# A change to a kernel

A Trainium2 kernel in raw Bass. Each change is traced through the code before it is run; then its result is given, and at the end why.

## The inputs

From the reference program:

~~~python
kernel_name = 'mk_flamingo_gated_d2_seqx_r8_01f360'
~~~

The reference program's inputs, by name, type and shape:

~~~text
x: float32 [16, 128, 256]
ctx_2048: float32 [16, 128, 256]
mask_Bx1x2048_fk1: float32 [16, 1, 256]
g_xattn: float32 [2]
g_ffn: float32 [2]
L0_xattn_Wq: float32 [128, 128]
L0_xattn_bq: float32 [128]
L0_xattn_Wk: float32 [128, 128]
L0_xattn_bk: float32 [128]
L0_xattn_Wv: float32 [128, 128]
L0_xattn_bv: float32 [128]
L0_ffn_w_r: float32 [256]
L0_ffn_b_r: float32 []
L0_ffn_w1: float32 [256, 1024]
L0_ffn_b1: float32 [1024]
L0_ffn_w2: float32 [1024, 256]
L0_ffn_b2: float32 [256]
L1_xattn_gamma: float32 []
L1_ffn_lut: float32 [16]
L1_ffn_gate_idx: int32 [688, 256]
L1_ffn_up_idx: int32 [688, 256]
L1_ffn_down_idx: int32 [256, 688]
~~~

## The kernel

This version passes the check below. Parts that the changes do not touch are left out, as marked.

~~~python
from contextlib import ExitStack
import numpy as np
import concourse.bass as bass
from concourse import mybir
F32 = mybir.dt.float32
F32R = mybir.dt.float32r
I32 = mybir.dt.int32
U32 = mybir.dt.uint32
ALU = mybir.AluOpType
ACT = mybir.ActivationFunctionType
AX = mybir.AxisListType
B, C, T = 16, 128, 256
NB = 2
NP = B // NB
N = NB * T
# ... lines 16 to 25 left out
        self.H = heads
        self.DH = 128 // heads
        self.HPG = 32 // self.DH
        self.NG = 4
        self.SHIFT = 98 if masked else 96
        self.KE = self.SHIFT + 2 * self.HPG
        self.U = heads * NB
        self.NT = heads // 4
        self.scale = 1.0 / float(np.sqrt(self.DH))
L0 = Layer(16, True)
L1 = Layer(8, False)
NEG0 = NEG / L0.scale
NEG_HI = float(np.round(NEG0 / 2048) * 2048)
NEG_LO = NEG0 - NEG_HI
def lim(count):
    return min(count, NP) if isinstance(count, int) else count
def due(count):
    return not isinstance(count, int) or count > 0
def settle(eng, passed, count=None):
    if not isinstance(count, int):
        eng.sem_inc(passed, 1)
def flamingo_kernel(nc, a, out):
    with ExitStack() as ctx:
        def sb(name, shape, dt=F32):
            return ctx.enter_context(nc.sbuf_tensor(name, shape, dt))
        def ps(name):
            return ctx.enter_context(nc.psum_tensor(name, [128, 512], F32))
        def sem(name):
            return ctx.enter_context(nc.semaphore(name))
# ... lines 55 to 76 left out
        ctx0, ctx1 = sb("ctx0", [128, NB, T]), sb("ctx1", [128, NB, T])
        xn0, xnf0, xn1, xnf1 = (sb(n, [128, NB, T]) for n in ("xn0", "xnf0", "xn1", "xnf1"))
# ... lines 79 to 81 left out
        mv = [sb(f"mv{i}", [128, NB, 2]) for i in range(4)]
        rstd = [sb(f"rstd{i}", [128, NB]) for i in range(4)]
# ... lines 84 to 94 stand in the diff
        KM = [sb(f"KM{i}", [128, L.H, N], F32R) for i, L in enumerate((L0, L1))]
        V = [sb(f"V{i}", [128, 2 * NB, L.H, 32]) for i, L in enumerate((L0, L1))]
        mx = sb("mx", [128, NB, 2, L0.H])
        PR = 8
# ... lines 99 to 104 stand in the diff
        oh = sb("oh", [128, NB, KEEP])
        ohT = sb("ohT", [128, 128])
# ... lines 107 to 122 left out
        ld_w, ld_b, ld_m, ld_i = sem("ld_w"), sem("ld_b"), sem("ld_m"), sem("ld_i")
        ld_in, ld_c1, ld_mb = sem("ld_in"), sem("ld_c1"), sem("ld_mb")
        set_z, set_o = sem("set_z"), sem("set_o")
        s_tg = sem("s_tg")
        lku = sem("lku")
        ln = [sem(f"ln{i}") for i in range(4)]
        xcp = sem("xcp")
# ... lines 130 to 140 stand in the diff
        g_sq, g_in, g_th, g_h = sem("g_sq"), sem("g_in"), sem("g_th"), sem("g_h")
        yp, yc, x2q, x2p, x2c = (sem(n) for n in ("yp", "yc", "x2q", "x2p", "x2c"))
# ... lines 143 to 155 stand in the diff
            if c < 8:
                w = (wg, wu)[c // 4]
                return w[:, :, :].rearrange("p d n -> p (d n)"), (c % 4) * 344, 344
            return wd[:, :, :].rearrange("p o n -> p (o n)"), (c - 8) * 384, 384
        def steps(i, m0=True, e0=True, f0=True, m1=True, f1=True):
            q, r, nx = i - 1, i - 2, i + 1
            if m0:
                yield "load", nx, 0
# ... lines 164 to 170 stand in the diff
                yield "up3", r, 0
            if m1:
# ... lines 173 to 177 left out
            for n in range(L0.U):
                if n in lut_at:
                    yield "lookup", 0, lut_at[n]
                if m0 and n == 4:
                    yield "norm0", nx, 0
                    yield "project0", nx, 0
                if e0:
                    yield "exp0", i, n
                if e0 and n % 4 == 2 and n >= 6:
# ... lines 187 to 190 left out
                    yield "up3", r, 2 + n // 6
                if m1 and 12 <= n < 28:
# ... lines 193 to 205 stand in the diff
                    yield "exp1", q, n
            for n in range(L0.U):
# ... lines 208 to 243 stand in the diff
                yield "resid1", q, 0
            if f0:
                yield "add2", i, 0
        def program(eng, step):
            for i in (-1, 0, 1, 2):
                for name, p, k in steps(i, m0=True, e0=i >= 0, f0=i >= 0, m1=i >= 1, f1=i >= 2):
# ... lines 250 to 256 left out
        def layer(name):
            i = int(name[-1])
            return i, (L0, L1)[i]
        @block.sync
        def _(sp):
            def rows(ap):
                return ap.rearrange("(a d) -> a d", a=1)
            def inputs0(p):
                if due(p):
                    sp.wait_ge(xcp, p)
                settle(sp, passed_sp, p)
                if due(p):
                    sp.wait_ge(s_vp, p)
                settle(sp, passed_sp, p)
# ... lines 271 to 279 stand in the diff
                pair = bass.ds(p * NB, NB)
                sp.dma_start(xin[:, :, :], a["x"][pair].rearrange("b c t -> c b t")).then_inc(ld_in, 16)
                sp.dma_start(ctx0[:, :, :], a["ctx_2048"][pair].rearrange("b c t -> c b t")).then_inc(ld_in, 16)
                sp.dma_start(mrA[:, :, :].rearrange("p b t -> p (b t)"),
                             a["mrow"][bass.ds(p, 1), :].to_broadcast([128, N])).then_inc(ld_in, 16)
                sp.dma_start(mc[:, :], a["mcol"][bass.ds(p, 1)].rearrange("a p k -> (a p) k")).then_inc(ld_in, 16)
            def context1(p):
                if due(4 * p):
                    sp.wait_ge(pl1, 4 * p)
                settle(sp, passed_sp, 4 * p)
                if due(p):
                    sp.wait_ge(v1p, p)
                settle(sp, passed_sp, p)
                sp.dma_start(ctx1[:, :, :], a["ctx_2048"][bass.ds(p * NB, NB)].rearrange("b c t -> c b t")).then_inc(ld_c1, 16)
            def target_mask(p):
                if due(p):
                    sp.wait_ge(om[0], p)
                settle(sp, passed_sp, p)
                sp.dma_start(mrB[:, :, :].rearrange("p b t -> p (b t)"),
                             a["mrow"][bass.ds(p, 1), :].to_broadcast([128, N])).then_inc(ld_mb, 16)
            for dst, src in ((ident, a["ident"]), (wq, a["wqT"]), (wk, a["wkT"]), (wv, a["wvT"]), (bqk, a["bqk"])):
# ... lines 301 to 306 stand in the diff
            sp.dma_start(br[:, :], a["br"].to_broadcast([128, 1])).then_inc(ld_b, 16)
            sp.dma_start(lut[:, :], rows(a["L1_ffn_lut"]).to_broadcast([128, LUT]).bitcast(U32)).then_inc(ld_b, 16)
            sp.dma_start(wg[:, :, :].bitcast(I32), a["gate_i"]).then_inc(ld_i, 16)
            sp.dma_start(wu[:, :, :].bitcast(I32), a["up_i"]).then_inc(ld_i, 16)
# ... lines 311 to 380 stand in the diff
                    target_mask(p)
                elif name == "route":
                    context1(p)
                elif name == "down3":
                    if due(p + 1):
                        sp.wait_ge(x4c, p + 1)
                    settle(sp, passed_sp, p + 1)
# ... lines 388 to 391 left out
        def _(pe):
            def mm(o, l, r, start=True, stop=True):
# ... lines 394 to 400 stand in the diff
                        pe.wait_ge(v1c, p - 1)
                    if due(p):
                        pe.wait_ge(cl[0], p)
# ... lines 404 to 406 left out
                    if due(p + 1):
                        pe.wait_ge(s_qf, p + 1)
                    mm(pa[:, :], wk[:, :], ctx0[:, :, :].rearrange("p b t -> p (b t)")).then_inc(s_kp, 1)
                    if due(p + 1):
                        pe.wait_ge(s_kf, p + 1)
# ... lines 412 to 416 left out
                elif name == "values1":
                    if due(16 * (p + 1)):
                        pe.wait_ge(ld_c1, 16 * (p + 1))
                    if due(lim(p + 2)):
                        pe.wait_ge(cl[0], lim(p + 2))
                    for b in range(NB):
                        for s in range(2):
                            j = 2 * b + s
                            last = nc.tensor.transpose(pa[:, 128 * j:128 * j + 128],
                                                       ctx1[:, b, 128 * s:128 * s + 128], ident[:, :])
# ... lines 427 to 436 stand in the diff
                            if due(L0.U * p):
                                pe.wait_ge(md[0], L0.U * p)
                        else:
                            if due(L0.U * lim(p + 2)):
                                pe.wait_ge(md[0], L0.U * lim(p + 2))
# ... lines 442 to 448 stand in the diff
                                  KM[i][0:L.SHIFT, h, b * T:b * T + T])
                    last.then_inc(mp[i], 1)
                elif name in ("shift0", "shift1"):
                    i, L = layer(name)
                    if due(L.U * (p + 1)):
                        pe.wait_ge(md[i], L.U * (p + 1))
                    if i == 0:
                        if due(p - 1):
                            pe.wait_ge(cl[1], p - 1)
                        if due(p + 1):
                            pe.wait_ge(s_vf, p + 1)
                    else:
                        if due(lim(p + 3)):
                            pe.wait_ge(s_vf, lim(p + 3))
                        if due(p + 1):
                            pe.wait_ge(v1c, p + 1)
                    for b in range(NB):
                        for s in range(2):
                            j = 2 * b + s
                            last = mm(pa[0:L.H, 128 * j:128 * j + 128], mx[:, b, s, 0:L.H], ident[:, :])
                    last.then_inc(cp[i], 1)
# ... lines 470 to 477 stand in the diff
                            if due(L0.U * p):
                                pe.wait_ge(ex[0], L0.U * p)
                        else:
                            if due(L0.U * lim(p + 2)):
                                pe.wait_ge(ex[0], L0.U * lim(p + 2))
# ... lines 483 to 491 left out
                elif name in ("pv0", "pv1"):
# ... lines 493 to 495 left out
                    if k == 0:
                        if due(p + 1):
                            pe.wait_ge((plv, v1c)[i], p + 1)
                        if i == 0:
                            if due(L1.NT * (p - 1)):
                                pe.wait_ge(og[1], L1.NT * (p - 1))
                            if due(L0.NT * p):
                                pe.wait_ge(og[0], L0.NT * p)
                        else:
                            if due(L0.NT * lim(p + 2)):
                                pe.wait_ge(og[0], L0.NT * lim(p + 2))
# ... lines 507 to 561 left out
                elif name == "turn3":
                    if due(8 * (p + 1)):
                        pe.wait_ge(ln[3], 8 * (p + 1))
                    if due(lim(p + 2)):
                        pe.wait_ge(x2c, lim(p + 2))
# ... lines 567 to 590 left out
                                      wd[0:OM[o], o, :], start=o == 0, stop=o == OC - 1)
                    last.then_inc(dnp, 1)
# ... lines 593 to 599 stand in the diff
                    for dst, bank, prod_, done, j in ((qf, pa, s_qp, s_qf, 0), (kf, pa, s_kp, s_kf, 1)):
                        if due(p + 1):
                            act.wait_ge(prod_, p + 1)
                        if due(6 * p):
                            act.wait_ge(pl0, 6 * p)
                        nc.scalar.activation(dst[:, :], bank[:, :], ACT.Identity, bias=bqk[:, j:j + 1]).then_inc(done, 1)
                elif name == "values1":
                    if due(p + 1):
                        act.wait_ge(v1p, p + 1)
                    if due(L1.U // 4 * p):
                        act.wait_ge(pvd[1], L1.U // 4 * p)
                    act.wait_ge(set_z, 5)
                    nc.scalar.copy(V[1][:, :, :, 0:L1.DH],
                                   pa[:, :].rearrange("p (j h d) -> p j h d", j=4, h=L1.H)).then_inc(v1c, 1)
                elif name in ("shift0", "shift1"):
                    i, L = layer(name)
# ... lines 616 to 628 stand in the diff
                    if due(L.U * p + k + 1):
                        act.wait_ge(sc[i], L.U * p + k + 1)
                    if k % 4 == 0:
# ... lines 632 to 634 left out
                        elif i == 0:
                            if due(L1.U // 4 * (p - 1)):
                                act.wait_ge(pvd[1], L1.U // 4 * (p - 1))
                            if due(L0.U // 4 * p):
                                act.wait_ge(pvd[0], L0.U // 4 * p)
                        else:
                            if due(L0.U // 4 * lim(p + 2)):
                                act.wait_ge(pvd[0], L0.U // 4 * lim(p + 2))
# ... lines 643 to 675 left out
        def _(dve):
# ... lines 677 to 697 left out
            def lookup(c):
# ... lines 699 to 705 left out
                m0, m1, m2, m3, t1, t2, t3 = (x[:, 0:n] for x in lk)
# ... lines 707 to 726 left out
            nc.vector.memset(f32(KM[1][:, :, :]), 0.0).then_inc(set_z, 1)
            dve.wait_ge(s_tg, 1)
            nc.vector.tensor_tensor(tgx[:, 0:1], tg[:, 2:3], gts[:, 4:5], ALU.mult).then_inc(s_tg, 1)
            nc.vector.tensor_scalar(tgx[:, 1:2], tg[:, 3:4], 0.5, None, ALU.mult).then_inc(s_tg, 1)
# ... lines 731 to 735 left out
            def step(name, p, k):
# ... lines 737 to 742 left out
                elif name == "norm1":
                    if due(p + 1):
                        dve.wait_ge(x2c, p + 1)
                    if due(4 * p):
                        dve.wait_ge(pl1, 4 * p)
                    norm(2, x2, xn1, p)
                elif name == "norm3":
                    if due(p + 1):
                        dve.wait_ge(xo[1], p + 1)
                    if due(16 * p):
                        dve.wait_ge(stored, 16 * p)
                    norm(3, x3, xnf1, p)
# ... lines 755 to 766 stand in the diff
                        dve.wait_ge(plv, p)
                    nc.vector.tensor_tensor(vf[:, :].rearrange("p (j n) -> p j n", j=4),
                                            pa[:, :].rearrange("p (j n) -> p j n", j=4),
                                            bv[:, :].unsqueeze(1).to_broadcast([128, 4, 128]), ALU.add).then_inc(s_vf, 1)
                elif name in ("max0", "max1"):
                    i, L = layer(name)
                    if due(L.U * p + k + 1):
                        dve.wait_ge(mp[i], L.U * p + k + 1)
                    if k == 0 and i == 0:
                        if due(p - 1):
                            dve.wait_ge(cp[1], p - 1)
                        if due(p):
                            dve.wait_ge(cp[0], p)
# ... lines 780 to 786 stand in the diff
                    i, L = layer(name)
                    if due(p + 1):
                        dve.wait_ge(ch[i], p + 1)
                    nc.vector.scalar_tensor_tensor(out=clo[0:L.H, :], in0=pa[0:L.H, :], scalar=-1.0,
                                                   in1=f32(chi[0:L.H, :]), op0=ALU.mult,
                                                   op1=ALU.subtract).then_inc(cl[i], 1)
                elif name in ("out0", "out1"):
                    i, L = layer(name)
                    if due(L.U // 4 * p + 2 * k + 2):
# ... lines 796 to 819 stand in the diff
                        if due(p + 1):
# ... lines 821 to 826 left out
                        nc.vector.scalar_tensor_tensor(out=flat(x1), in0=Oc[:, :], scalar=tg[:, 0:1], in1=flat(xr0),
                                                       op0=ALU.mult, op1=ALU.add).then_inc(xo[0], 1)
                    else:
                        if due(p + 1):
                            dve.wait_ge(dv[1], p + 1)
                        if due(p):
# ... lines 833 to 838 stand in the diff
                    if due(p):
# ... lines 840 to 847 left out
                    for b in range(NB):
# ... lines 849 to 851 left out
                        nc.vector.tensor_tensor_reduce(prod[:, :], xnf0[:, b, :], wr[:, :], 1.0, 0.0, ALU.mult,
                                                       ALU.add, rs[:, b, 0:1]).then_inc(rt, 1)
                    if due(12 * p + 2):
                        dve.wait_ge(rt, 12 * p + 2)
                    for b in range(NB):
                        nc.vector.tensor_scalar(rs[:, b, 1:2], rs[:, b, 0:1], br[:, 0:1], None, ALU.add).then_inc(rt, 1)
                    if due(12 * p + 4):
                        dve.wait_ge(rt, 12 * p + 4)
                    for b in range(NB):
                        nc.vector.tensor_scalar(sbc[:, b, :], tril[:, :], 0.0, rs[:, b, 1:2], ALU.mult,
                                                ALU.add).then_inc(rt, 1)
# ... lines 863 to 923 left out
                elif name == "down3":
                    if due(p + 1):
                        dve.wait_ge(dnp, p + 1)
                    nc.vector.scalar_tensor_tensor(out=xnf1[:, :, :], in0=pf[:, :].rearrange("p (b t) -> p b t", b=NB),
                                                   scalar=tgx[:, 1:2], in1=x3[:, :, :],
                                                   op0=ALU.mult, op1=ALU.add).then_inc(x4c, 1)
            program(dve, step)
        @block.gpsimd
        def _(pool):
            for i, L in enumerate((L0, L1)):
                nc.gpsimd.memset(V[i][:, :, :, L.DH:32], 0.0).then_inc(set_v, 1)
            nc.gpsimd.memset(mhalf[:, :], -0.5).then_inc(set_v, 1)
            pool.wait_ge(set_v, 3)
            for i, L in enumerate((L0, L1)):
                nc.gpsimd.memset(V[i][:, :, :, L.DH:2 * L.DH], 1.0).then_inc(set_z, 1)
            def split(src, hi, lo, sm, n):
                settle(pool, passed_pool)
                nc.gpsimd.tensor_scalar(hi, src, 1.0, None, ALU.mult).then_inc(sm, 1)
                if due(n):
                    pool.wait_ge(sm, n)
                nc.gpsimd.tensor_tensor(lo, src, f32(hi), ALU.subtract).then_inc(sm, 1)
            def step(name, p, k):
                flat = lambda t: t[:, :, :].rearrange("p b t -> p (b t)")
# ... lines 947 to 950 left out
                    nc.gpsimd.tensor_tensor(rstd[i][:, :], rstd[i][:, :], mhalf[:, :], ALU.pow).then_inc(ln[i], 1)
# ... lines 952 to 969 stand in the diff
                    if due(L0.U // 4 * p):
                        pool.wait_ge(pvd[0], L0.U // 4 * p)
                    nc.gpsimd.tensor_tensor(V[0][:, :, :, 0:L0.DH], vf[:, :].rearrange("p (j h d) -> p j h d", j=4, h=L0.H),
                                            mc[:, :].unsqueeze(2).unsqueeze(3).to_broadcast([128, 4, L0.H, L0.DH]),
                                            ALU.mult).then_inc(plv, 1)
                elif name == "split1":
                    if due(8 * (p + 1)):
# ... lines 977 to 986 stand in the diff
                    if due(p):
                        pool.wait_ge(xo[0], p)
                    settle(pool, passed_pool)
                    nc.gpsimd.tensor_scalar(flat(xr0), flat(xin), 1.0, None, ALU.mult).then_inc(xcp, 1)
                elif name == "resid0":
# ... lines 992 to 995 left out
                    nc.gpsimd.tensor_tensor(Oc[:, :], Oc[:, :], flat(mrB), ALU.mult).then_inc(om[0], 1)
                elif name == "gelu":
# ... lines 998 to 1000 left out
                    nc.gpsimd.tensor_scalar(gz[:, :], gz[:, :], 0.044715, 1.0, ALU.mult, ALU.add).then_inc(g_in, 1)
                    if due(2 * p + 1):
                        pool.wait_ge(g_in, 2 * p + 1)
                    nc.gpsimd.tensor_tensor(gz[:, :], gz[:, :], z[:, :], ALU.mult).then_inc(g_in, 1)
            program(pool, step)
def kernel(**inputs):
# ... lines 1007 to 1012 left out
    laid = {
        "x": v["x"], "ctx_2048": v["ctx_2048"],
        "wqT": v["L0_xattn_Wq"].T, "wkT": v["L0_xattn_Wk"].T, "wvT": v["L0_xattn_Wv"].T,
        "bqk": _np.stack([v["L0_xattn_bq"], v["L0_xattn_bk"]], 1), "L0_xattn_bv": v["L0_xattn_bv"],
        "gts": _np.stack([v["g_xattn"][0], v["g_ffn"][0], v["g_xattn"][1], v["g_ffn"][1],
                          v["L1_xattn_gamma"]]).reshape(1, 5),
        "mrow": v["mask_Bx1x2048_fk1"].reshape(NP, N),
# ... lines 1020 to 1022 left out
        "L0_ffn_w2": v["L0_ffn_w2"], "L0_ffn_b2": v["L0_ffn_b2"],
# ... lines 1024 to 1029 stand in the diff
    nc = _bacc.Bacc("TRN2", target_bir_lowering=False, num_devices=1)
    arrays, aps = {}, {}
    for name, x in laid.items():
        x = _np.ascontiguousarray(x)
        arrays[f"in_{name}"] = x
        aps[name] = nc.dram_tensor(f"in_{name}", x.shape, _mybir.dt.from_np(x.dtype), kind="ExternalInput").ap()
    out = nc.dram_tensor("out", (B, C, T), _mybir.dt.from_np(_np.dtype("float32")), kind="ExternalOutput").ap()
# ... lines 1037 to 1039 left out
~~~

## The check

Each version is built for the chip and then run in the instruction-level simulator with its race detector on. The run must end, and the outputs must be finite and agree with the reference within bounds. A version can fail by a data race, a semaphore race, a deadlock, NaN or inf, wrong values, a read of memory that it has not written, or a refusal by the build. The simulator fills memory that was never written with NaN and refuses most reads of bytes that still belong to an earlier tile.

## Change 1, to the kernel above

~~~diff
--- before.py
+++ after.py
@@ -84,11 +84,11 @@
         qf = sb("qf", [128, N])
         kf = sb("kf", [128, N])
         vf = sb("vf", [128, N])
-        qh, ql, kh, kl = (sb(n, [128, N], F32R) for n in ("qh", "ql", "kh", "kl"))
+        qhl, khl = sb("qhl", [128, 2, N], F32R), sb("khl", [128, 2, N], F32R)
         mrows, srows = sb("mrows", [128, N]), sb("srows", [128, N])
-        ngh = mrows[32:33, :].bitcast(F32R)
-        ngl = mrows[64:65, :].bitcast(F32R)
-        mt = mrows[96:98, :].bitcast(F32R)
+        ng = mrows[0:2, :].bitcast(F32R)
+        mt = mrows[32:34, :].bitcast(F32R)
+        negs = sb("negs", [2, 1])
         chi, clo = srows[0:L0.H, :].bitcast(F32R), srows[32:32 + L0.H, :].bitcast(F32R)
         ones = srows[64:66, :]
         QT = [sb(f"QT{i}", [128, L.NG, N], F32R) for i, L in enumerate((L0, L1))]
@@ -99,6 +99,14 @@
         P = sb("P", [128, PR, 512])
         OG = sb("OG", [128, 2, 512])
         Oc, Dc = sb("Oc", [128, N]), sb("Dc", [128, N])
+        Dn = sb("Dn", [128, 64])
+        def scratch(name, shape):
+            return nc.dram_tensor(name, shape, F32, kind="Internal").ap()
+        q_parts = [scratch(f"q_parts{i}", (2, 128, N)) for i in range(2)]
+        k_parts = [scratch(f"k_parts{i}", (2, 128, N)) for i in range(2)]
+        shifts = [scratch(f"shifts{i}", (L.H, 2, N)) for i, L in enumerate((L0, L1))]
+        outputs = [scratch(f"outputs{i}", (L.H, 32, N)) for i, L in enumerate((L0, L1))]
+        recips = [scratch(f"recips{i}", (L.H, N)) for i, L in enumerate((L0, L1))]
         rs = sb("rs", [128, NB, 4])
         prod = sb("prod", [128, T])
         sbc = sb("sbc", [128, NB, 128])
@@ -130,11 +138,13 @@
         s_qp, s_qf, s_kp, s_kf, s_vp, s_vf = (sem(n) for n in ("s_qp", "s_qf", "s_kp", "s_kf", "s_vp", "s_vf"))
         pl0, pl1, pm, plv = sem("pl0"), sem("pl1"), sem("pm"), sem("plv")
         v1p, v1c = sem("v1p"), sem("v1c")
-        asm = [sem("asm0"), sem("asm1")]
+        qw, kw, qa, ma = ([sem(f"{n}{i}") for i in range(2)] for n in ("qw", "kw", "qa", "ma"))
+        ka = [[sem(f"ka{i}{g}") for g in range(L.HPG)] for i, L in enumerate((L0, L1))]
         mp, md = [sem("mp0"), sem("mp1")], [sem("md0"), sem("md1")]
-        cp, ch, cl, cd = ([sem(f"{n}{i}") for i in range(2)] for n in ("cp", "ch", "cl", "cd"))
+        cp, ch, cl, cw, cd = ([sem(f"{n}{i}") for i in range(2)] for n in ("cp", "ch", "cl", "cw", "cd"))
         sc, ex, pvd, og = ([sem(f"{n}{i}") for i in range(2)] for n in ("sc", "ex", "pvd", "og"))
-        oc = [[sem(f"oc{i}{j}") for j in range(2)] for i in range(2)]
+        ow = [[sem(f"ow{i}{j}") for j in range(2)] for i in range(2)]
+        dr, ocr, rw, dcr = ([sem(f"{n}{i}") for i in range(2)] for n in ("dr", "ocr", "rw", "dcr"))
         rc, dv, om, xo = ([sem(f"{n}{i}") for i in range(2)] for n in ("rc", "dv", "om", "xo"))
         rt, rtp, rr, set_v = sem("rt"), sem("rtp"), sem("rr"), sem("set_v")
         xsp, xsc, hp, hz = sem("xsp"), sem("xsc"), sem("hp"), sem("hz")
@@ -143,13 +153,14 @@
         xtp, xtc, gup, s_th, s_ga, s_h1 = (sem(n) for n in ("xtp", "xtc", "gup", "s_th", "s_ga", "s_h1"))
         passed_sp, passed_dve, passed_pool = sem("passed_sp"), sem("passed_dve"), sem("passed_pool")
         dnp, x4c, stored = sem("dnp"), sem("x4c"), sem("stored")
-        NASM = [3 * L0.NG + 3 * L0.H + 3, 3 * L1.NG + 3 * L1.H]
-        NCD = [2 * L0.H, 2 * L1.H]
         def f32(ap):
             return ap.bitcast(F32)
         block = ctx.enter_context(nc.Block())
         def unit(k):
             return 4 * (k // 8) + k % 4, k // 4 % 2
+        def max_unit(L, k):
+            g, G = k // (2 * L.NG), k // 2 % L.NG
+            return L.HPG * G + g, k % 2, g
         LKC = 19
         LKN = LKC * 12
         def lookup_chunk(c):
@@ -164,7 +175,10 @@
             if m1:
                 yield "norm1", q, 0
                 yield "split1", q, 0
+                yield "store1", q, 0
                 yield "assemble1", q, 0
+                for g in range(L1.HPG):
+                    yield "keys1", q, g
             if f1:
                 yield "norm3", r, 0
                 yield "turn3", r, 0
@@ -193,13 +207,23 @@
                     yield "max1", q, n - 12
                 if f1 and n == 28:
                     yield "down3", r, 0
+                if m0 and n == 16:
+                    yield "store0", nx, 0
                 if m1 and n == 28:
                     yield "shift1", q, 0
+            if m0:
+                yield "assemble0", nx, 0
+                yield "keys0", nx, 0
             if e0:
                 yield "pv0", i, L0.U // 4 - 1
                 yield "out0", i, L0.NT - 1
             if m0:
-                yield "assemble0", nx, 0
+                yield "keys0", nx, 1
+                yield "keys0", nx, 2
+            if e0:
+                yield "gather0", i, 0
+            if m0:
+                yield "keys0", nx, 3
                 yield "values0", nx, 0
             for n in range(6):
                 if m1:
@@ -208,36 +232,41 @@
                 if n in lut_at2:
                     yield "lookup", 0, lut_at2[n]
                 if n == 1 and e0:
+                    yield "invert0", i, 0
+                if n == 4 and e0:
                     yield "resid0", i, 0
-                if n == 1 and m0:
+                if n == 4 and m0:
                     yield "keep0", nx, 0
-                if n == 1 and f0:
+                if n == 4 and f0:
                     yield "route", i, 0
                 if m0:
                     yield "max0", nx, n
-                if m1 and n % 3 == 0 and n < 30:
-                    u = 6 + n // 3
+                if m1 and n % 2 == 0 and n < 20:
+                    u = 6 + n // 2
                     yield "exp1", q, u
                     if u % 4 == 2:
                         yield "pv1", q, (u - 6) // 4
                         if u == 14:
                             yield "out1", q, 0
                 if f0:
-                    if n == 5:
+                    if n == 8:
                         yield "rank", i, 0
-                    if n == 9:
+                    if n == 12:
                         yield "pick", i, 0
-                    if n in (12, 14):
-                        yield "up2", i, (n - 12) // 2
-                    if n == 15:
+                    if n in (14, 16):
+                        yield "up2", i, (n - 14) // 2
+                    if n == 17:
                         yield "gelu", i, 0
-                    if n == 24:
+                    if n == 25:
                         yield "down2", i, 0
-                    if n == 27:
+                    if n == 28:
                         yield "spread", i, 0
-                if n == 28 and m1:
+                if n == 19 and m1:
                     yield "pv1", q, L1.U // 4 - 1
                     yield "out1", q, 1
+                    yield "gather1", q, 0
+                if n == 23 and m1:
+                    yield "invert1", q, 0
             if m0:
                 yield "shift0", nx, 0
             if m1:
@@ -271,9 +300,9 @@
                 if due(p):
                     sp.wait_ge(plv, p)
                 settle(sp, passed_sp, p)
-                if due(3 * p):
-                    sp.wait_ge(pm, 3 * p)
-                settle(sp, passed_sp, 3 * p)
+                if due(2 * p):
+                    sp.wait_ge(pm, 2 * p)
+                settle(sp, passed_sp, 2 * p)
                 if due(6 * p):
                     sp.wait_ge(pl0, 6 * p)
                 settle(sp, passed_sp, 6 * p)
@@ -301,6 +330,7 @@
                 sp.dma_start(dst[:, :], src).then_inc(ld_w, 16)
             sp.dma_start(bv[:, :], rows(a["L0_xattn_bv"]).to_broadcast([128, 128])).then_inc(ld_w, 16)
             sp.dma_start(gts[:, :], a["gts"].to_broadcast([128, 5])).then_inc(ld_w, 16)
+            sp.dma_start(negs[:, :], a["negs"]).then_inc(ld_w, 16)
             sp.dma_start(tril[:, :], a["tril"]).then_inc(ld_b, 16)
             sp.dma_start(iota[:, :], a["iota"].to_broadcast([128, KEEP])).then_inc(ld_b, 16)
             sp.dma_start(wr[:, :], rows(a["L0_ffn_w_r"]).to_broadcast([128, T])).then_inc(ld_b, 16)
@@ -311,70 +341,109 @@
             sp.dma_start(wd[:, :, :].bitcast(I32), a["down_i"]).then_inc(ld_i, 16)
             sp.wait_ge(set_z, 5)
             for L, km in ((L0, KM[0]), (L1, KM[1])):
-                for h in range(L.H):
-                    r = L.SHIFT + 2 * (h % L.HPG)
-                    sp.dma_start(f32(km[r:r + 2, h, :]), ones[:, :]).then_inc(set_o, 16)
+                for g in range(L.HPG):
+                    r = L.SHIFT + 2 * g
+                    sp.dma_start(f32(km[r:r + 2, g::L.HPG, :]),
+                                 ones[:, :].unsqueeze(1).to_broadcast([2, L.NG, N])).then_inc(set_o, 16)
             sp.dma_start(w1[:, :, :], a["L0_ffn_w1"].rearrange("(k p) n -> p k n", p=128)).then_inc(ld_m, 16)
             sp.dma_start(b1[:, :], a["b1c"]).then_inc(ld_m, 16)
             sp.dma_start(w2[:, :, :], a["L0_ffn_w2"].rearrange("(k p) n -> p k n", p=128)).then_inc(ld_m, 16)
             sp.dma_start(b2[:, :], rows(a["L0_ffn_b2"]).to_broadcast([128, T])).then_inc(ld_m, 16)
             def step(name, p, k):
-                if name in ("assemble0", "assemble1"):
-                    i, L = layer(name)
-                    if due((6, 4)[i] * (p + 1)):
-                        sp.wait_ge((pl0, pl1)[i], (6, 4)[i] * (p + 1))
-                    settle(sp, passed_sp, (6, 4)[i] * (p + 1))
+                if name in ("store0", "store1"):
+                    i, L = layer(name)
+                    for half, (src, dst, written, read) in enumerate(((qhl, q_parts, qw, qa), (khl, k_parts, kw, ka))):
+                        done = (6, 4)[i] * p + ((3, 6), (2, 4))[i][half]
+                        sp.wait_ge((pl0, pl1)[i], done)
+                        settle(sp, passed_sp, done)
+                        if half == 0:
+                            if due(p):
+                                sp.wait_ge(qa[i], 48 * p)
+                            settle(sp, passed_sp, p)
+                        else:
+                            for g in range(L.HPG):
+                                if due(p):
+                                    sp.wait_ge(ka[i][g], 48 * p)
+                                settle(sp, passed_sp, p)
+                        sp.dma_start(dst[i].rearrange("j p n -> p j n"), f32(src[:, :, :])).then_inc(written[i], 16)
+                elif name in ("assemble0", "assemble1"):
+                    i, L = layer(name)
+                    sp.wait_ge(qw[i], 16 * (p + 1))
+                    settle(sp, passed_sp, p)
                     if due(L.U * p):
                         sp.wait_ge(sc[i], L.U * p)
-                    settle(sp, passed_sp, L.U * p)
-                    for j, src in enumerate((qh, qh, ql)):
-                        for G in range(L.NG):
-                            sp.dma_start(f32(QT[i][32 * j:32 * j + 32, G, :]),
-                                         f32(src[32 * G:32 * G + 32, :])).then_inc(asm[i], 16)
-                    for j, src in enumerate((kh, kl, kh)):
-                        for h in range(L.H):
-                            r = 32 * j + L.DH * (h % L.HPG)
-                            sp.dma_start(f32(KM[i][r:r + L.DH, h, :]),
-                                         f32(src[L.DH * h:L.DH * h + L.DH, :])).then_inc(asm[i], 16)
+                    settle(sp, passed_sp, p)
+                    q = q_parts[i].rearrange("j (G p) n -> j p G n", G=L.NG)
+                    for j, part in enumerate((0, 0, 1)):
+                        sp.dma_start(f32(QT[i][32 * j:32 * j + 32, :, :]), q[part]).then_inc(qa[i], 16)
                     if i == 0:
-                        if due(3 * (p + 1)):
-                            sp.wait_ge(pm, 3 * (p + 1))
-                        settle(sp, passed_sp, 3 * (p + 1))
+                        sp.wait_ge(pm, 2 * (p + 1))
+                        settle(sp, passed_sp, p)
                         sp.dma_start(f32(QT[0][96:98, :, :]),
-                                     f32(mt[:, :]).unsqueeze(1).to_broadcast([2, L.NG, N])).then_inc(asm[0], 16)
-                        for j, src in enumerate((ngh, ngl)):
-                            sp.dma_start(f32(KM[0][96 + j:97 + j, :, :]),
-                                         f32(src[:, :]).unsqueeze(1).to_broadcast([1, L.H, N])).then_inc(asm[0], 16)
+                                     f32(mt[:, :]).unsqueeze(1).to_broadcast([2, L.NG, N])).then_inc(ma[0], 16)
+                        sp.dma_start(f32(KM[0][96:98, :, :]),
+                                     f32(ng[:, :]).unsqueeze(1).to_broadcast([2, L.H, N])).then_inc(ma[0], 16)
+                    sp.wait_ge(kw[i], 16 * (p + 1))
+                    settle(sp, passed_sp, p)
+                elif name in ("keys0", "keys1"):
+                    i, L = layer(name)
+                    keys = k_parts[i].rearrange("j (G g d) n -> j g d G n", G=L.NG, g=L.HPG)
+                    for j, part in enumerate((0, 1, 0)):
+                        r = 32 * j + L.DH * k
+                        sp.dma_start(f32(KM[i][r:r + L.DH, k::L.HPG, :]), keys[part, k]).then_inc(ka[i][k], 16)
                 elif name in ("shift0", "shift1"):
                     i, L = layer(name)
-                    if due(p + 1):
-                        sp.wait_ge(cl[i], p + 1)
-                    settle(sp, passed_sp, p + 1)
+                    sp.wait_ge(cl[i], p + 1)
+                    settle(sp, passed_sp, p)
+                    if due(p):
+                        sp.wait_ge(cd[i], 16 * p)
+                    settle(sp, passed_sp, p)
                     for j, src in enumerate((chi, clo)):
-                        for h in range(L.H):
-                            r = L.SHIFT + 2 * (h % L.HPG) + j
-                            sp.dma_start(f32(QT[i][r:r + 1, h // L.HPG, :]), f32(src[h:h + 1, :])).then_inc(cd[i], 16)
+                        sp.dma_start(shifts[i][:, j, :], f32(src[0:L.H, :])).then_inc(cw[i], 16)
+                    sp.wait_ge(cw[i], 32 * (p + 1))
+                    settle(sp, passed_sp, p)
+                    sp.dma_start(f32(QT[i][L.SHIFT:L.KE, :, :]),
+                                 shifts[i].rearrange("(G g) j n -> (g j) G n", G=L.NG)).then_inc(cd[i], 16)
                 elif name in ("out0", "out1"):
                     i, L = layer(name)
-                    if due(L.NT * p + k + 1):
-                        sp.wait_ge(og[i], L.NT * p + k + 1)
-                    settle(sp, passed_sp, L.NT * p + k + 1)
-                    if k == 0 and i == 0:
+                    sp.wait_ge(og[i], L.NT * p + k + 1)
+                    settle(sp, passed_sp, p)
+                    if k == 0:
+                        if due(p):
+                            sp.wait_ge(ocr[i], 16 * p)
+                        settle(sp, passed_sp, p)
+                        if due(p):
+                            sp.wait_ge(dr[i], 16 * p)
+                        settle(sp, passed_sp, p)
+                    sp.dma_start(outputs[i][4 * k:4 * k + 4].rearrange("h c n -> (h c) n"),
+                                 OG[:, k % 2, :]).then_inc(ow[i][k % 2], 16)
+                elif name in ("gather0", "gather1"):
+                    i, L = layer(name)
+                    for slot in range(2):
+                        sp.wait_ge(ow[i][slot], 8 * L.NT * (p + 1))
+                        settle(sp, passed_sp, p)
+                    if i == 0:
                         if due(p - 1):
                             sp.wait_ge(xo[1], p - 1)
                         settle(sp, passed_sp, p - 1)
                         if due(p):
                             sp.wait_ge(xo[0], p)
                         settle(sp, passed_sp, p)
-                    if k == 0 and i == 1:
-                        if due(lim(p + 2)):
-                            sp.wait_ge(xo[0], lim(p + 2))
-                        settle(sp, passed_sp, lim(p + 2))
-                    for g in range(4):
-                        r = L.DH * (4 * k + g)
-                        for dst, q in ((Oc, 0), (Dc, L.DH)):
-                            sp.dma_start(dst[r:r + L.DH, :],
-                                         OG[32 * g + q:32 * g + q + L.DH, k % 2, :]).then_inc(oc[i][k % 2], 16)
+                    else:
+                        sp.wait_ge(xo[0], lim(p + 2))
+                        settle(sp, passed_sp, p)
+                    w = L.H * N // 128
+                    sp.dma_start(Dn[:, 0:w], outputs[i][:, L.DH, :].rearrange("h (j n) -> h j n", n=w)).then_inc(dr[i], 16)
+                    sp.dma_start(Oc[:, :], outputs[i][:, 0:L.DH, :]).then_inc(ocr[i], 16)
+                elif name in ("invert0", "invert1"):
+                    i, L = layer(name)
+                    w = L.H * N // 128
+                    sp.wait_ge(rc[i], p + 1)
+                    settle(sp, passed_sp, p)
+                    sp.dma_start(recips[i].rearrange("h (j n) -> h j n", n=w), Dn[:, 0:w]).then_inc(rw[i], 16)
+                    sp.wait_ge(rw[i], 16 * (p + 1))
+                    settle(sp, passed_sp, p)
+                    sp.dma_start(Dc[:, :], recips[i].unsqueeze(1).to_broadcast([L.H, L.DH, N])).then_inc(dcr[i], 16)
                 elif name == "load":
                     inputs0(p)
                 elif name == "keep0":
@@ -394,7 +463,7 @@
                 return nc.tensor.matmul(o, l, r, start=start, stop=stop, skip_group_check=True)
             def step(name, p, k):
                 if name == "project0":
-                    pe.wait_ge(ld_w, 16 * 7)
+                    pe.wait_ge(ld_w, 16 * 8)
                     if due(8 * (p + 1)):
                         pe.wait_ge(ln[0], 8 * (p + 1))
                     if due(p - 1):
@@ -427,10 +496,14 @@
                     last.then_inc(v1p, 1)
                 elif name in ("max0", "max1"):
                     i, L = layer(name)
+                    h, b, g = max_unit(L, k)
+                    if k % (2 * L.NG) == 0:
+                        pe.wait_ge(ka[i][g], 48 * (p + 1))
                     if k == 0:
-                        if due(16 * NASM[i] * (p + 1)):
-                            pe.wait_ge(asm[i], 16 * NASM[i] * (p + 1))
-                        pe.wait_ge(set_o, 16 * (L0.H + L1.H))
+                        pe.wait_ge(qa[i], 48 * (p + 1))
+                        if i == 0:
+                            pe.wait_ge(ma[0], 32 * (p + 1))
+                        pe.wait_ge(set_o, 16 * (L0.HPG + L1.HPG))
                         if i == 0:
                             if due(L1.U * (p - 1)):
                                 pe.wait_ge(md[1], L1.U * (p - 1))
@@ -442,7 +515,6 @@
                     elif k >= 2:
                         if due(L.U * p + k - 1):
                             pe.wait_ge(md[i], L.U * p + k - 1)
-                    h, b = k // 2, k % 2
                     for s in range(2):
                         q0 = b * T + 128 * s
                         last = mm(mxp[k % 2][:, T * s:T * s + T], QT[i][0:L.SHIFT, h // L.HPG, q0:q0 + 128],
@@ -470,8 +542,7 @@
                 elif name in ("exp0", "exp1"):
                     i, L = layer(name)
                     if k == 0:
-                        if due(16 * NCD[i] * (p + 1)):
-                            pe.wait_ge(cd[i], 16 * NCD[i] * (p + 1))
+                        pe.wait_ge(cd[i], 16 * (p + 1))
                         if i == 0:
                             if due(L1.U * (p - 1)):
                                 pe.wait_ge(ex[1], L1.U * (p - 1))
@@ -593,7 +664,7 @@
             program(pe, step)
         @block.scalar
         def _(act):
-            act.wait_ge(ld_w, 16 * 7)
+            act.wait_ge(ld_w, 16 * 8)
             nc.scalar.activation(tg[:, :], gts[:, 0:4], ACT.Tanh).then_inc(s_tg, 1)
             def step(name, p, k):
                 if name == "project0":
@@ -616,13 +687,12 @@
                     if due(p + 1):
                         act.wait_ge(cp[i], p + 1)
                     if i == 0:
-                        if due(16 * NCD[1] * (p - 1)):
-                            act.wait_ge(cd[1], 16 * NCD[1] * (p - 1))
-                        if due(16 * NCD[0] * p):
-                            act.wait_ge(cd[0], 16 * NCD[0] * p)
+                        if due(p - 1):
+                            act.wait_ge(cw[1], 32 * (p - 1))
+                        if due(p):
+                            act.wait_ge(cw[0], 32 * p)
                     else:
-                        if due(16 * NCD[0] * lim(p + 2)):
-                            act.wait_ge(cd[0], 16 * NCD[0] * lim(p + 2))
+                        act.wait_ge(cw[0], 32 * lim(p + 2))
                     nc.scalar.activation(chi[0:L.H, :], pa[0:L.H, :], ACT.Copy, scale=-1.0).then_inc(ch[i], 1)
                 elif name in ("exp0", "exp1"):
                     i, L = layer(name)
@@ -755,12 +825,11 @@
                 elif name == "lookup":
                     lookup(k)
                 elif name == "project0":
-                    if due(16 * NASM[0] * p):
-                        dve.wait_ge(asm[0], 16 * NASM[0] * p)
+                    if due(p):
+                        dve.wait_ge(ma[0], 32 * p)
                     m = mrA[:, :, :].rearrange("p b t -> p (b t)")
                     nc.vector.tensor_scalar(mt[:, :], m[0:2, :], 1.0, None, ALU.mult).then_inc(pm, 1)
-                    nc.vector.tensor_scalar(ngh[:, :], m[0:1, :], -1.0, NEG_HI, ALU.add, ALU.mult).then_inc(pm, 1)
-                    nc.vector.tensor_scalar(ngl[:, :], m[0:1, :], -1.0, NEG_LO, ALU.add, ALU.mult).then_inc(pm, 1)
+                    nc.vector.tensor_scalar(ng[:, :], m[0:2, :], -1.0, negs[:, 0:1], ALU.add, ALU.mult).then_inc(pm, 1)
                     if due(p + 1):
                         dve.wait_ge(s_vp, p + 1)
                     if due(p):
@@ -780,7 +849,7 @@
                     if k == 0 and i == 1:
                         if due(lim(p + 2)):
                             dve.wait_ge(cp[0], lim(p + 2))
-                    h, b = k // 2, k % 2
+                    h, b, _ = max_unit(L, k)
                     nc.vector.tensor_reduce(mx[:, b, :, h], mxp[k % 2][:, :].rearrange("p (s t) -> p s t", s=2),
                                             AX.X, ALU.max).then_inc(md[i], 1)
                 elif name in ("shift0", "shift1"):
@@ -796,24 +865,20 @@
                         dve.wait_ge(pvd[i], L.U // 4 * p + 2 * k + 2)
                     if k >= 2:
                         if due(128 * (2 * p + 1)):
-                            dve.wait_ge(oc[i][k % 2], 128 * (2 * p + 1))
+                            dve.wait_ge(ow[i][k % 2], 16 * (2 * p + 1))
                     elif i == 0:
-                        if due(128 * (p - 1)):
-                            dve.wait_ge(oc[1][k % 2], 128 * (p - 1))
-                        if due(128 * 2 * p):
-                            dve.wait_ge(oc[0][k % 2], 128 * 2 * p)
+                        if due(p - 1):
+                            dve.wait_ge(ow[1][k % 2], 16 * (p - 1))
+                        if due(p):
+                            dve.wait_ge(ow[0][k % 2], 32 * p)
                     else:
                         if due(128 * 2 * lim(p + 2)):
-                            dve.wait_ge(oc[0][k % 2], 128 * 2 * lim(p + 2))
+                            dve.wait_ge(ow[0][k % 2], 32 * lim(p + 2))
                     nc.vector.tensor_copy(OG[:, k % 2, :], pv[:, :]).then_inc(og[i], 1)
                 elif name in ("resid0", "resid1"):
                     i, L = layer(name)
-                    for slot in range(2):
-                        if due(128 * L.NT // 2 * (p + 1)):
-                            dve.wait_ge(oc[i][slot], 128 * L.NT // 2 * (p + 1))
-                    nc.vector.reciprocal(Dc[:, :], Dc[:, :]).then_inc(rc[i], 1)
-                    if due(p + 1):
-                        dve.wait_ge(rc[i], p + 1)
+                    dve.wait_ge(ocr[i], 16 * (p + 1))
+                    dve.wait_ge(dcr[i], 16 * (p + 1))
                     nc.vector.tensor_tensor(Oc[:, :], Oc[:, :], Dc[:, :], ALU.mult).then_inc(dv[i], 1)
                     flat = lambda t: t[:, :, :].rearrange("p b t -> p (b t)")
                     if i == 0:
@@ -833,6 +898,11 @@
                             dve.wait_ge(x4c, p)
                         nc.vector.scalar_tensor_tensor(out=flat(x3), in0=Oc[:, :], scalar=tgx[:, 0:1], in1=flat(x2),
                                                        op0=ALU.mult, op1=ALU.add).then_inc(xo[1], 1)
+                elif name in ("invert0", "invert1"):
+                    i, L = layer(name)
+                    dve.wait_ge(dr[i], 16 * (p + 1))
+                    w = L.H * N // 128
+                    nc.vector.reciprocal(Dn[:, 0:w], Dn[:, 0:w]).then_inc(rc[i], 1)
                 elif name == "route":
                     if due(p + 1):
                         dve.wait_ge(xo[0], p + 1)
@@ -952,18 +1022,19 @@
                 elif name == "project0":
                     if due(64 * (p + 1)):
                         pool.wait_ge(ld_in, 64 * (p + 1))
-                    if due(16 * NASM[0] * p):
-                        pool.wait_ge(asm[0], 16 * NASM[0] * p)
-                    if due(16 * NASM[1] * (p - 1)):
-                        pool.wait_ge(asm[1], 16 * NASM[1] * (p - 1))
+                    for stored_parts in (qw, kw):
+                        if due(p):
+                            pool.wait_ge(stored_parts[0], 16 * p)
+                        if due(p - 1):
+                            pool.wait_ge(stored_parts[1], 16 * (p - 1))
                     m = flat(mrA)
-                    for j, (t, done, hi, lo) in enumerate(((qf, s_qf, qh, ql), (kf, s_kf, kh, kl))):
+                    for j, (t, done, hi, lo) in enumerate(((qf, s_qf, qhl[:, 0, :], qhl[:, 1, :]), (kf, s_kf, khl[:, 0, :], khl[:, 1, :]))):
                         if due(p + 1):
                             pool.wait_ge(done, p + 1)
                         nc.gpsimd.tensor_tensor(t[:, :], t[:, :], m, ALU.mult).then_inc(pl0, 1)
                         if due(6 * p + 3 * j + 1):
                             pool.wait_ge(pl0, 6 * p + 3 * j + 1)
-                        split(t[:, :], hi[:, :], lo[:, :], pl0, 6 * p + 3 * j + 2)
+                        split(t[:, :], hi, lo, pl0, 6 * p + 3 * j + 2)
                 elif name == "values0":
                     if due(p + 1):
                         pool.wait_ge(s_vf, p + 1)
@@ -977,10 +1048,10 @@
                         pool.wait_ge(ln[2], 8 * (p + 1))
                     if due(16 * (p + 1)):
                         pool.wait_ge(ld_c1, 16 * (p + 1))
-                    if due(16 * NASM[0] * lim(p + 2)):
-                        pool.wait_ge(asm[0], 16 * NASM[0] * lim(p + 2))
-                    split(flat(xn1), qh[:, :], ql[:, :], pl1, 4 * p + 1)
-                    split(flat(ctx1), kh[:, :], kl[:, :], pl1, 4 * p + 3)
+                    for stored_parts in (qw, kw):
+                        pool.wait_ge(stored_parts[0], 16 * lim(p + 2))
+                    split(flat(xn1), qhl[:, 0, :], qhl[:, 1, :], pl1, 4 * p + 1)
+                    split(flat(ctx1), khl[:, 0, :], khl[:, 1, :], pl1, 4 * p + 3)
                 elif name == "keep0":
                     if due(8 * (p + 1)):
                         pool.wait_ge(ln[0], 8 * (p + 1))
@@ -1024,6 +1095,7 @@
         "L1_ffn_lut": v["L1_ffn_lut"],
         "gate_i": chunks(v["L1_ffn_gate_idx"].T, 2), "up_i": chunks(v["L1_ffn_up_idx"].T, 2),
         "down_i": chunks(v["L1_ffn_down_idx"].T, OC),
+        "negs": _np.array([[NEG_HI], [NEG_LO]], _np.float32),
         "ident": _np.eye(128, dtype=_np.float32), "tril": _np.tril(_np.ones((128, 128), _np.float32), -1),
         "iota": _np.arange(KEEP, dtype=_np.float32).reshape(1, KEEP),
     }
~~~

### Trace

1. The hunks in order.
 - Buffers: qh/ql/kh/kl become qhl and khl [128,2,N]; ng moves to mrows[0:2], mt to mrows[32:34]; negs [2,1] and Dn [128,64] are new; q_parts, k_parts, shifts, outputs and recips are new DRAM scratch.
 - Semaphores: asm and oc go; qw, kw, qa, ma, ka, cw, ow, dr, ocr, rw, dcr come. NASM and NCD go; max_unit reorders heads.
 - Steps: store, keys, gather and invert are added; assemble0, resid0, keep0, route, exp1, rank to spread, pv1 and out1 move.
 - SP: pm counts 2 per pair; negs load; fewer set_o DMAs; store, assemble, keys, shift, out, gather, invert.
 - PE, ACT, DVE, Pool: waits follow, the reciprocal moves to Dn, and the host adds "negs".

2. Do the initial counts agree? ld_w gets five looped loads, bv, gts and negs: 8, and PE and ACT wait 16 * 8. DVE reads negs after `dve.wait_ge(s_tg, 1)`, and that increment is from ACT's tanh, behind all of ld_w. set_o gets HPG DMAs per layer, 4 + 2 = 6; PE waits 16 * 6. Rows SHIFT+2g, heads g::HPG: L0 rows 98..105, heads 0,4,8,12 for g=0. Closed.

3. Is the mask pair right and legal? mrows[0:2] and [32:34] start at partitions 0 and 32; the inputs mrA and negs both start at 0. The result is (m-1)*negs, with NEG_HI in row 0 and NEG_LO in row 1, copied to KM[0][96:98]; mt twice goes to QT[0][96:98]. The same product as before. pm rises by 2 per pair, and SP waits 2 * (p + 1). DVE rewrites after ma[0] >= 32p, two DMAs per pair, so the earlier reads have ended.

4. The hi/lo buffers are shared by both layers. Pool's pl0 gives hi, lo at 6p+2, 6p+3, then 6p+5, 6p+6; store0 waits 6p+3 and 6p+6. pl1 gives 4p+2 and 4p+4; store1 waits those. For overwrites, in round i split1 (p=i-1) waits qw[0], kw[0] >= 16*(i+1), which layer 0 reached with pairs 0..i. project0 (p=i+1) waits qw[1], kw[1] >= 16*i, pairs 0..i-1, stored at the start of the round. At the drain lim caps 9 to 8, all there are. Ordered both ways.

5. DRAM scratch for q and k. The Trainium skill's DMA page says that DMAs through one engine are not ordered and only the full completion semaphore shows that data landed. assemble waits `qw[i], 16 * (p + 1)` before reading q_parts, and kw before any keys step. Rewriting waits qa >= 48p (three DMAs) and every ka[i][g] >= 48p (three per g). Closed for p=0 by due, and for later pairs by those waits.

6. QT and KM. assemble waits sc >= L.U*p, so score matmuls of the previous pair are done, and keys follow on SP. PE max waits qa 48(p+1), ma 32(p+1) and ka[g] 48(p+1) at k=0,8,16,24 (L0) or 0,8 (L1). max_unit: L0 k=0 gives h=0; k=8 gives g=1, h=1; k=31 gives G=3, g=3, h=15, b=1. Each group uses only keys with its own g, written for head HPG*G+g, rows 32j+DH*g. All 32 and all 16 units are covered once.

7. Shift rows. chi and clo are stored as shifts[:, j, :]; cw rises 32 per pair, and SP waits 32(p+1) before the read. "(G g) j n -> (g j) G n" merges because g steps 2N and j steps N; rows are SHIFT+2g+j, 8 rows for L0 and 4 for L1. The rewrite of shifts waits cd >= 16p. ACT's chi waits cw[0] 32*lim(p+2) or cw[1] 32*(p-1); clo follows through ch. PE exp waits cd 16(p+1). Closed.

8. Output staging. L0 has NT=4, so each ow[0] slot gets 32 per pair; L1 gets 16. gather waits 8*NT*(p+1): 32 and 16. DVE's out k=2 waits 16(2p+1), the first copy of the slot, so no two DMAs share a slot semaphore in flight. Across layers it waits 32*lim(p+2) and 16(p-1). outputs rewritten at k=0 only after ocr and dr >= 16p.

9. Gather and invert. w is 64 and 32; 16*8 and 8*16 rows make 128. Channel DH holds the sum, since V has ones at DH:2DH. DVE inverts after dr, SP writes recips after rc, waits rw, then broadcasts each head over DH rows into Dc. Head h at rows DH*h agrees with Oc. resid waits ocr and dcr. Sums in, reciprocals out: values match.

10. Can gather1 overwrite Oc while resid1 of the previous pair reads it? In round i it waits xo[0] >= i+1, and resid0 i follows resid1 i-2 on DVE. In drain round 8, lim gives 8, met in round 7 before resid1 of pair 6. There SP's ow wait needs og[1] of pair 7, which DVE raises after norm3 of pair 6 waited xo[1] >= 7. So it is still ordered; recips and Dc ride on the same chain.

11. Deadlock? Every engine follows one step order. store0 at n=16 needs project0 from n=4; gather0 needs the last out0, just before; invert0 at n=1 needs gather0; resid0 at n=4 needs invert0. target_mask waits om[0] >= i+1, raised by resid0 just before. exp1 units 6..15 fall at n=0..18; pv1 3 and out1 1 at n=19; gather1 19, invert1 23, resid1 at the end. No wait points to a later step. Whether rank through spread share a bank with the moved exp1 is in left-out lines.

12. Would the build refuse something? Oc[:, :] is [128,512] against a DRAM source [H,DH,512]; Dn and Dc likewise. Element counts agree, 65536 and 8192, and the SBUF side steps partitions only in dim 0. The Trainium skill does not say that the ranks must match; this is the main open point. SBUF grows by about 260 bytes per partition, and all new DMAs touch SBUF or DRAM, not PSUM.

13. No fault emerges from the counts. The riskiest new access is the Oc/Dn gather from outputs, which is closed by the two ow waits and the xo wait. Remaining doubt lies in the mixed-rank DMAs and any unseen bank sharing. The forecast is a pass.

Verdict before the run: it passes the check (chance of passing: 73 in 100).

### Result

The version passed the check.

## Why change 1 passed

A near version deadlocked:

~~~text
DeadlockException: Deadlock detected!
simulate(): machine quiescent with 17 timeline(s) still parked — deadlock:
  Core 0: DVE waits for PL, PL waits for DVE.
  The program has branches, so an instruction said to be still to come may never run.
  Core 0: DVE is stuck at I-4895 (EventSemaphore, just before kernel.py:891): om0 (Sem180) is 0 and must be >= 1. PL I-6762 (TensorTensor, kernel.py:1066) would add 1, but comes 3 instructions after I-6758, where PL is stuck; 4 more instructions would add to it.
  Core 0: PL is stuck at I-6758 (EventSemaphore, just before kernel.py:1060): x
~~~

From that version to this one:

~~~diff
--- before.py
+++ after.py
@@ -234,8 +234,9 @@
                 if n == 1 and e0:
                     yield "invert0", i, 0
-                if n == 1 and m0:
-                    yield "keep0", nx, 0
                 if n == 4 and e0:
                     yield "resid0", i, 0
+                if n == 4 and m0:
+                    yield "keep0", nx, 0
+                if n == 4 and f0:
                     yield "route", i, 0
                 if m0:
~~~

The easiest break is the place of `keep0` once `resid0` moved from `n == 1` to `n == 4`. Pool's `keep0` step waits `pool.wait_ge(xo[0], p)` with p = nx = i+1. That count is reached only by DVE's `resid0` of pair i, whose last instruction does `.then_inc(xo[0], 1)`. DVE in that step first needs `om[0]`, which Pool's own `resid0` raises. Pool must therefore meet `resid0` before `keep0`.

The near version yielded `keep0` at `n == 1` and `resid0` at `n == 4`. In round 0 Pool would wait for xo[0] >= 1 with its `resid0` still ahead, while DVE waited in `resid0`. The message says so: DVE is stuck because "om0 (Sem180) is 0 and must be >= 1", and the Pool TensorTensor that adds 1 "comes 3 instructions after I-6758, where PL is stuck". The name of Pool's semaphore is cut off after "x"; xo0 is likely.

Here `if n == 4 and m0:` with `yield "keep0", nx, 0` stands after `yield "resid0", i, 0`, so the cycle is gone. The kernel before the change had the same order, both at `n == 1`. The rule, that an engine runs its waits in program order, is borne out by the message. No chip run is shown.

The trace in hindsight. Step 11 decided it: "Every engine follows one step order", with no wait pointing to a later step. It named `target_mask` and om[0], but not Pool's `pool.wait_ge(xo[0], p)` in `keep0`, the wait on which the near version hung; step 13 took the Oc/Dn gather as the riskiest access instead.



The result settles, for the build and simulator, step 12's doubt over the mixed-rank DMAs and step 11's over any bank sharing of the moved exp1. The latter rested on left-out lines.

To carry over. When a change moves a step within an order that all engines share, list that step's waits on every engine and check that each needed increment, and what the incrementing engine itself waits for, comes from an earlier step in the new order, or from the same step without a cycle.
